# A change to a kernel

A Trainium2 kernel in Tile for eight cores. Each change is traced through the code before it is run; then its result is given, and at the end why.

## The inputs

From the reference program:

~~~python
kernel_name = 'mk_adj_resnorm_d1_adj_r2_8c29f2'
_drawn_inputs = setup_float32
def setup_float32(seed: int=0):
    np.random.seed(seed)
    _w = jnp.asarray
    def _rec_inputs():
        import jax
        import jax.numpy as jnp
        _gk = jax.random.key(0)
        x = -0.000929 + 1 * jax.random.normal(jax.random.fold_in(_gk, 1), (1354, 128), jnp.float32)
        _a = jax.random.bernoulli(jax.random.fold_in(_gk, 2), 0.00295421, (1354, 1354))
        _af = _a.astype(jnp.float32)
        adj = _af
        return (x, adj)
    x, adj = _rec_inputs()
    def _L0_gnn_setup():
        import jax, jax.numpy as jnp
        import numpy as np
        N = 4096
        F_IN = 128
        FILTERS = 128
        EDGE_PROB = 0.004
        key = jax.random.key(0)
        k_x, k_a, k_w1, k_w2, k_w3 = jax.random.split(key, 5)
        x = jax.random.normal(k_x, (N, F_IN), dtype=jnp.float32)
        A = (jax.random.uniform(k_a, (N, N)) < EDGE_PROB).astype(jnp.float32)
        scale = 1.0 / np.sqrt(F_IN)
        W1 = jax.random.normal(k_w1, (F_IN, FILTERS), dtype=jnp.float32) * scale
        W2 = jax.random.normal(k_w2, (F_IN, FILTERS), dtype=jnp.float32) * scale
        W3 = jax.random.normal(k_w3, (F_IN, FILTERS), dtype=jnp.float32) * scale
        return {'x': x, 'A': A, 'W1': W1, 'W2': W2, 'W3': W3}
    _L0_gnn_all = _L0_gnn_setup()
    _L0_gnn_in = {k: v for k, v in _L0_gnn_all.items() if k in ('W1', 'W2', 'W3')}
    del _L0_gnn_all
    return {'x': x, 'adj': adj, 'L0_gnn_W1': _L0_gnn_in['W1'], 'L0_gnn_W2': _L0_gnn_in['W2'], 'L0_gnn_W3': _L0_gnn_in['W3']}
def setup_float32(seed=0):
    import zlib
    import numpy as np
    out = dict(_drawn_inputs(seed))
    spreads = {}
    factors = {}
    for name, (base, spread) in spreads.items():
        noise = np.random.default_rng([zlib.crc32(name.encode()), seed]).standard_normal(out[name].shape)
        drawn = base * np.exp(spread * noise) if base else spread * noise
        out[name] = jnp.asarray(drawn.astype(out[name].dtype))
    for name, factor in factors.items():
        out[name] = (out[name] * factor).astype(out[name].dtype)
    return out
def setup_inputs():
    return {k: jnp.asarray(v).astype(jnp.bfloat16) for k, v in setup_float32(0).items()}
~~~

## The kernel

This version passes the check below.

~~~python
import concourse.bass as bass
from concourse import mybir
N, F, C = 1354, 128, 8
J = (6, 5)
Q = (15, 16)
R = (Q[0] * J[0], Q[1] * J[1])
START = (0, N - C * R[1])
K = (START[1] // J[0], C * Q[1])
OFF = (0, 128)
W = 256
H = (0, 64, F)
BF = mybir.dt.bfloat16
FP = mybir.dt.float32
PSUM = bass.MemoryType.PSUM
GROUPS = [list(range(C))]
LOCAL = 13
def input_shard_spec():
    return {}
def kernel(tc, ins, outs):
    nc = tc.nc
    x, adj = ins["x"], ins["adj"]
    w = [ins["L0_gnn_W%d" % i] for i in (1, 2, 3)]
    out = outs[0]
    ACT = mybir.ActivationFunctionType
    ALU = mybir.AluOpType
    EN = mybir.EngineType
    AX = mybir.AxisListType
    def rows(src, c):
        return src[START[c]:START[c] + C * R[c], :]
    with (
        tc.sbuf_pool(name="sb", bufs=1) as sb,
        tc.tile_pool(name="pa", bufs=1, space=PSUM) as pa,
    ):
        wz = sb.tile([128, 512], BF, name="wz")
        ar = [sb.tile([R[t], N], BF, name="ar%d" % t) for t in range(2)]
        xs = [sb.tile([C * Q[c], J[c], F], BF, name="xs%d" % c) for c in range(2)]
        sel = [sb.tile([C * Q[c], Q[c]], BF, name="sel%d" % c) for c in range(2)]
        wt = [sb.tile([F, F], BF, name="w%d" % i) for i in range(3)]
        wc = [sb.tile([F, F], BF, name="wc%d" % i) for i in range(3)]
        at = [sb.tile([128, J[c], W], BF, name="at%d" % c) for c in range(2)]
        xt = [sb.tile([F, 128], BF, name="xt%d" % t) for t in range(2)]
        yp = [[sb.tile([R[t], H[h + 1] - H[h]], BF, name="yp%d_%d" % (t, h)) for h in range(2)] for t in range(2)]
        gp = [[sb.tile([C * Q[t], J[t], H[h + 1] - H[h]], BF, name="gp%d_%d" % (t, h)) for h in range(2)]
              for t in range(2)]
        gat = [[[sb.tile([C * Q[t], J[t], H[h + 1] - H[h]], BF, name="g%d_%d_%d" % (s, t, h)) for h in range(2)]
                for t in range(2)] for s in range(2)]
        y = [[[sb.tile([R[t], H[h + 1] - H[h]], BF, name="y%d_%d_%d" % (s, t, h)) for h in range(2)]
              for t in range(2)] for s in range(2)]
        yo = [sb.tile([R[t], F], BF, name="yo%d" % t) for t in range(2)]
        go = [sb.tile([C * Q[t], J[t], F], BF, name="go%d" % t) for t in range(2)]
        def tiles(src, c):
            return rows(src, c).rearrange("(m k) f -> m k f", k=J[c])
        nc.scalar.dma_start(out=xs[0][:], in_=tiles(x, 0))
        nc.scalar.dma_start(out=xs[1][:], in_=tiles(x, 1))
        nc.scalar.dma_start(out=wt[2][:], in_=w[2][:, :])
        pid = nc.sync.partition_id()
        base = [nc.s_assert_within(pid * R[t], 0, (C - 1) * R[t]) for t in range(2)]
        def own(src, t):
            return rows(src, t)[bass.ds(base[t], R[t]), :]
        cut = 128 * J[0]
        nc.sync.dma_start(out=ar[0][:, 0:cut], in_=own(adj, 0)[:, 0:cut])
        nc.sync.dma_start(out=ar[0][:, cut:N], in_=own(adj, 0)[:, cut:N])
        nc.sync.dma_start(out=ar[1][:], in_=own(adj, 1))
        ident = sb.tile([128, 128], BF, name="ident")
        nc.gpsimd.memset(ident[:], 0.0)
        masked = nc.gpsimd.affine_select(
            out=ident[:], in_=ident[:], compare_op=ALU.not_equal, fill=1.0, base=0,
            pattern=[[-1, 128]], channel_multiplier=1)
        pads = []
        for t in range(2):
            for u in range(2):
                pads.append(nc.gpsimd.memset(at[t][:, :, OFF[u] + R[u] - R[u] % 2:OFF[u] + 128], 0.0))
            pads.append(nc.gpsimd.memset(xt[t][:, R[t] - R[t] % 2:128], 0.0))
        w2_load = nc.gpsimd.dma_start(out=wt[1][:], in_=w[1][:, :])
        w1_load = nc.gpsimd.dma_start(out=wt[0][:], in_=w[0][:, :])
        chain = [masked] + pads + [w2_load, w1_load]
        for sooner, later in zip(chain, chain[1:]):
            tc.add_manual_dep(later.ins, sooner.ins.name, mybir.DependencyInfo(
                mybir.DependencyClass.NoSync, mybir.DependencyReason.SCHED_ONLY), reason="needed in this order")
        ws = [sb.tile([F, 1], FP, name="ws%d" % i) for i in range(3)]
        def minus_mean(i):
            wj = sb.tile([F, F], BF, name="wj%d" % i)
            nc.vector.tensor_scalar(wj[:], wt[i][:], -1.0 / F, None, op0=ALU.mult, op1=ALU.add, accum_out=ws[i][:])
        def center(i):
            nc.vector.tensor_scalar(wc[i][:], wt[i][:], ws[i][:], 1.0 / 3, op0=ALU.add, op1=ALU.mult)
        pwarm = pa.tile([128, 512], FP, name="f")
        def warm(n, width=128):
            for _ in range(n):
                nc.tensor.matmul(pwarm[:, 0:width], wz[:, 0:128], wz[:, 0:width], start=True, stop=True)
        shared = [gp[t][h][:] for h in range(2) for t in range(2)] + [gat[s][t][h][:] for s in range(2) for t in range(2) for h in range(2)] + [go[t][:] for t in range(2)]
        with (
            tc.manual_schedule(engines={EN.PE, EN.DVE, EN.Activation}),
            tc.collective(replica_groups=GROUPS, sems=len(shared), shared_outs=shared) as cc,
        ):
            def bcast(sem, dst, src, pattern, held=None, **sizes):
                inc = cc.remote_dma_broadcast_einops(
                    dst, src, remote_sem=cc.sems[sem], local_sem=cc.sems[LOCAL], repeat=pattern, sizes=sizes)
                sources.append(src)
                earlier, trigger = trigger_of.get(0), cc.last_trigger
                trigger_of[0] = trigger
                if earlier is not None:
                    tc.add_manual_dep(trigger.ins, earlier.ins.name, mybir.DependencyInfo(
                        mybir.DependencyClass.NoSync, mybir.DependencyReason.SCHED_ONLY), reason="pieces leave in this order")
                if held is not None:
                    held.append((inc, dst, trigger))
                    if len(held) < 2:
                        return trigger
                    wait = cc.wait_inc(cc.sems[sem], sum(i for i, _, _ in held), acquire=[d for _, d, _ in held])
                    for _, _, e in held:
                        tc.declare_no_dep(wait.ins, e.ins, reason="the arrival count covers the own rows")
                    return trigger
                wait = cc.wait_inc(cc.sems[sem], inc, acquire=[dst])
                tc.declare_no_dep(wait.ins, trigger.ins, reason="the arrival count covers the own rows")
                if sem >= 11:
                    tc.add_manual_dep(wait.ins, trigger.ins.name, mybir.DependencyInfo(
                        mybir.DependencyClass.NoSync, mybir.DependencyReason.SCHED_ONLY), reason="the send comes first")
                return trigger
            sent = {}
            trigger_of = {}
            sources = []
            def arrived(reader, key):
                tc.declare_no_dep(reader.ins, sent[key].ins, reason="the arrival count covers the own rows")
            def send(s, t, h):
                sent[s, t, h] = bcast(3 + 4 * s + 2 * t + h, gat[s][t][h][:], y[s][t][h][:],
                      "R (q k) f -> S (R q) k f", k=J[t])
            def columns(t, c, k):
                k0 = START[c] + k
                return ar[t][:, k0:k0 + 127 * J[c] + 1:J[c]]
            def turn(t, c, k0, k1, p, copy, between=()):
                n = R[t]
                for k in range(k0, k1):
                    nc.tensor.transpose(p[:, k - k0, 0:n], columns(t, c, k), ident[:n, :n])
                    for step in between:
                        step()
                    between = ()
                copy(at[c][:, k0:k1, OFF[t]:OFF[t] + n], p[:, 0:k1 - k0, 0:n])
            def bank(name):
                return pa.tile([128, 6, 128], BF, name=name)
            def own_features(t):
                p = pa.tile([128, J[t], Q[t]], FP, name="bc"[t])
                for k in range(J[t]):
                    nc.tensor.matmul(p[:, k, :], xs[t][:, k, :], sel[t][:], start=True, stop=True)
                copy = nc.vector.tensor_copy if t else nc.scalar.copy
                copy(xt[t][:, 0:R[t]].rearrange("f (q k) -> f k q", k=J[t]), p[:])
            held = []
            def share(t, h):
                sent["p", t, h] = bcast((t, 2)[h], gp[t][h][:], yp[t][h][:], "R (q k) f -> S (R q) k f",
                                        held=held if h else None, k=J[t])
            def third(t):
                p = pa.tile([128, F], FP, name="de"[t])
                if t == 0:
                    nc.tensor.matmul(p[:], xt[t][:], wt[2][:], start=True, stop=False)
                    nc.tensor.matmul(p[:], xt[t][:], low[:].to_broadcast([F, F]), start=False, stop=True)
                    for h in range(2):
                        nc.scalar.activation(yp[t][h][:], p[0:R[t], H[h]:H[h + 1]], ACT.Copy, scale=1.0 / 3)
                    share(0, 0)
                    return
                nc.tensor.matmul(p[:], xt[t][:], wc[2][:], start=True, stop=True)
                nc.scalar.copy(yp[t][0][:], p[0:R[t], H[0]:H[1]])
                share(1, 0)
                share(0, 1)
                def rest():
                    nc.vector.tensor_copy(yp[t][1][:], p[0:R[t], H[1]:H[2]])
                    share(1, 1)
                return rest
            def product(s, p, order, done, open_groups):
                for c, h, t, *ks in order:
                    f = slice(H[h], H[h + 1])
                    if c == 3:
                        nc.tensor.matmul(p(t, h), xt[t][:], wc[1][:, f], start=False, stop=False)
                        continue
                    for k in range(*(ks or (J[c],))):
                        if s == 0:
                            g, key = gp[c][h][0:K[c], k, :], ("p", c, h)
                        else:
                            g, key = gat[s - 1][c][h][0:K[c], k, :], (s - 1, c, h)
                        mm = nc.tensor.matmul(p(t, h), at[c][0:K[c], k, OFF[t]:OFF[t] + 128], g,
                                              start=not open_groups and c == 0 and k == 0,
                                              stop=(c == 1 and (s < 2 or h == 1) and k == J[c] - 1))
                        arrived(mm, key)
                    if c == 1 and k == J[c] - 1:
                        done(t, h)
            def piece(s, p):
                def leave(t, h):
                    nc.scalar.copy(y[s][t][h][:], p[h][t][0:R[t], :])
                    send(s, t, h)
                return leave
            nc.vector.memset(wz[:], 0.0)
            vid = nc.vector.partition_id()
            junk = sb.tile([128, 1], FP, name="junk")
            nc.vector.memset(junk[:], 1.0)
            nc.scalar.activation(junk[:], junk[:], ACT.Abs_reciprocal_sqrt)
            for c in range(2):
                first = nc.s_assert_within(vid * Q[c], 0, (C - 1) * Q[c])
                nc.vector.tensor_copy(sel[c][:], ident[0:C * Q[c], bass.ds(first, Q[c])])
            level = sb.tile([128, 128], BF, name="level")
            nc.vector.tensor_scalar(level[:], ident[:], -1.0 / F, None, op0=ALU.add)
            low = sb.tile([F, 1], BF, name="low")
            least = sb.tile([F, F], BF, name="least")
            nc.vector.tensor_scalar(least[:], wt[2][:], -1.0 / F, None, op0=ALU.mult, op1=ALU.add, accum_out=low[:])
            warm(5, 512)
            own_features(0)
            warm(1, 512)
            nc.vector.tensor_copy(ws[2][:], low[:])
            own_features(1)
            center(2)
            third(0)
            pf = [pa.tile([128, F], FP, name="gh"[t]) for t in range(2)]
            def residual(t):
                nc.tensor.matmul(pf[t][:], xt[t][:], level[:], start=True, stop=False)
            dve, act = nc.vector.tensor_copy, nc.scalar.copy
            turn(0, 0, 0, 3, bank("a"), dve)
            later = []
            turn(0, 0, 3, 6, bank("b"), act, between=[lambda: later.append(third(1))])
            later[0]()
            turn(0, 1, 0, 3, bank("c"), act)
            minus_mean(1)
            turn(0, 1, 3, 5, bank("f"), dve)
            for h in range(2):
                f = slice(H[h], H[h + 1])
                after = nc.gpsimd.tensor_scalar(wc[1][:, f], wt[1][:, f], ws[1][:], 1.0 / 3, op0=ALU.add, op1=ALU.mult)
                tc.add_manual_dep(after.ins, trigger_of[0].ins.name, mybir.DependencyInfo(
                    mybir.DependencyClass.NoSync, mybir.DependencyReason.SCHED_ONLY), reason="pieces leave in this order")
                trigger_of[0] = after
            turn(1, 0, 0, 3, bank("d"), dve)
            turn(1, 0, 3, 6, bank("e"), act)
            turn(1, 1, 0, 3, bank("a"), dve)
            turn(1, 1, 3, 5, bank("b"), act)
            minus_mean(0)
            center(0)
            p1 = [[pa.tile([128, H[h + 1] - H[h]], FP, name=n) for n in names] for h, names in enumerate(("cd", "fe"))]
            product(0, lambda t, h: p1[h][t][:],
                    [(0, 0, 0), (1, 0, 0, 0, 4), (3, 0, 0), (1, 0, 0, 4, 5), (0, 0, 1), (3, 0, 1), (1, 0, 1),
                     (0, 1, 0), (3, 1, 0), (1, 1, 0), (0, 1, 1), (3, 1, 1), (1, 1, 1)], piece(0, p1), False)
            p2 = [[pa.tile([128, H[h + 1] - H[h]], FP, name=n) for n in names] for h, names in enumerate(("ab", "cd"))]
            for h in range(2):
                for t in range(2):
                    nc.tensor.matmul(p2[h][t][:], xt[t][:], wc[0][:, H[h]:H[h + 1]],
                                     start=True, stop=False)
            product(1, lambda t, h: p2[h][t][:],
                    [(0, 0, 0), (0, 0, 1, 0, 5), (1, 0, 0), (0, 0, 1, 5, 6), (1, 0, 1),
                     (0, 1, 0), (0, 1, 1, 0, 4), (1, 1, 0), (0, 1, 1, 4, 6), (1, 1, 1)], piece(1, p2), True)
            residual(0)
            residual(1)
            def finish(t, h):
                if h == 0:
                    return
                n = R[t]
                sq = sb.tile([n, F], BF, name="sq%d" % t)
                ss = sb.tile([n, 1], FP, name="ss%d" % t)
                nc.scalar.activation(sq[:], pf[t][0:n, :], ACT.Square, scale=F ** -0.5, accum_out=ss[:])
                nc.scalar.activation(ss[:], ss[:], ACT.Abs_reciprocal_sqrt, bias=1e-5)
                nc.vector.tensor_tensor(yo[t][0:n, :], pf[t][0:n, :], ss[:].to_broadcast([n, F]), op=ALU.mult)
                sent[t] = bcast(11 + t, go[t][:], yo[t][:], "R (q k) f -> S (R q) k f", k=J[t])
            product(2, lambda t, h: pf[t][:, H[h]:H[h + 1]],
                    [(0, 0, 0), (0, 0, 1), (1, 0, 1), (1, 0, 0, 0, 4),
                     (0, 1, 1), (1, 0, 0, 4, 5), (1, 1, 1), (0, 1, 0), (1, 1, 0)], finish, True)
            cc.wait_inc(cc.sems[LOCAL], len(sources) * nc.gpsimd.remote_dma_broadcast_local_sem_inc,
                        acquire_for_writing=sources, block_collective=True)
        for c in (1, 0):
            dst = out[START[c]:START[c] + K[c] * J[c], :].rearrange("(m k) f -> m k f", k=J[c])
            store = nc.sync.dma_start(out=dst, in_=go[c][0:K[c]])
            tc.declare_no_dep(store.ins, sent[c].ins, reason="the arrival count covers the own rows")
            tc.add_manual_dep(store.ins, sent[c].ins.name, mybir.DependencyInfo(
                mybir.DependencyClass.NoSync, mybir.DependencyReason.SCHED_ONLY), reason="the send comes first")
~~~

## The check

Each version is built for the chip and then run in the instruction-level simulator with its race detector on. The run must end, and the outputs must be finite and agree with the reference within bounds. A version can fail by a data race, a semaphore race, a deadlock, NaN or inf, wrong values, a read of memory that it has not written, or a refusal by the build. The simulator fills memory that was never written with NaN and refuses most reads of bytes that still belong to an earlier tile. Tile gives a tile its slot at its first write; tiles of one tag take their slots in the order in which the code first writes them, while other ready work may be reordered; a deadlock over slots is found when the kernel is built.

## Change 1, to the kernel above

~~~diff
--- before.py
+++ after.py
@@ -83,7 +83,11 @@
             nc.vector.tensor_scalar(wj[:], wt[i][:], -1.0 / F, None, op0=ALU.mult, op1=ALU.add, accum_out=ws[i][:])
         def center(i):
             nc.vector.tensor_scalar(wc[i][:], wt[i][:], ws[i][:], 1.0 / 3, op0=ALU.add, op1=ALU.mult)
-        pwarm = pa.tile([128, 512], FP, name="f")
+        counts = {}
+        def psum(shape, dtype, place):
+            counts[place] = counts.get(place, -1) + 1
+            return pa.tile(shape, dtype, name="%s%d" % (place, counts[place]), offset=2048 * "abcdefgh".index(place))
+        pwarm = psum([128, 512], FP, "f")
         def warm(n, width=128):
             for _ in range(n):
                 nc.tensor.matmul(pwarm[:, 0:width], wz[:, 0:128], wz[:, 0:width], start=True, stop=True)
@@ -116,6 +120,7 @@
                         mybir.DependencyClass.NoSync, mybir.DependencyReason.SCHED_ONLY), reason="the send comes first")
                 return trigger
             sent = {}
+            early = []
             trigger_of = {}
             sources = []
             def arrived(reader, key):
@@ -135,9 +140,9 @@
                     between = ()
                 copy(at[c][:, k0:k1, OFF[t]:OFF[t] + n], p[:, 0:k1 - k0, 0:n])
             def bank(name):
-                return pa.tile([128, 6, 128], BF, name=name)
+                return psum([128, 6, 128], BF, name)
             def own_features(t):
-                p = pa.tile([128, J[t], Q[t]], FP, name="bc"[t])
+                p = psum([128, J[t], Q[t]], FP, "bc"[t])
                 for k in range(J[t]):
                     nc.tensor.matmul(p[:, k, :], xs[t][:, k, :], sel[t][:], start=True, stop=True)
                 copy = nc.vector.tensor_copy if t else nc.scalar.copy
@@ -147,7 +152,7 @@
                 sent["p", t, h] = bcast((t, 2)[h], gp[t][h][:], yp[t][h][:], "R (q k) f -> S (R q) k f",
                                         held=held if h else None, k=J[t])
             def third(t):
-                p = pa.tile([128, F], FP, name="de"[t])
+                p = psum([128, F], FP, "de"[t])
                 if t == 0:
                     nc.tensor.matmul(p[:], xt[t][:], wt[2][:], start=True, stop=False)
                     nc.tensor.matmul(p[:], xt[t][:], low[:].to_broadcast([F, F]), start=False, stop=True)
@@ -176,8 +181,10 @@
                             g, key = gat[s - 1][c][h][0:K[c], k, :], (s - 1, c, h)
                         mm = nc.tensor.matmul(p(t, h), at[c][0:K[c], k, OFF[t]:OFF[t] + 128], g,
                                               start=not open_groups and c == 0 and k == 0,
-                                              stop=(c == 1 and (s < 2 or h == 1) and k == J[c] - 1))
+                                              stop=(c == 1 and k == J[c] - 1))
                         arrived(mm, key)
+                        for reader in early:
+                            tc.declare_no_dep(mm.ins, reader.ins, reason="the other half of the features")
                     if c == 1 and k == J[c] - 1:
                         done(t, h)
             def piece(s, p):
@@ -205,9 +212,10 @@
             own_features(1)
             center(2)
             third(0)
-            pf = [pa.tile([128, F], FP, name="gh"[t]) for t in range(2)]
+            pf = [psum([128, 2, 512], FP, "ge"[t]) for t in range(2)]
             def residual(t):
-                nc.tensor.matmul(pf[t][:], xt[t][:], level[:], start=True, stop=False)
+                for h in range(2):
+                    nc.tensor.matmul(pf[t][:, h, 0:H[1]], xt[t][:], level[:, H[h]:H[h + 1]], start=True, stop=False)
             dve, act = nc.vector.tensor_copy, nc.scalar.copy
             turn(0, 0, 0, 3, bank("a"), dve)
             later = []
@@ -228,11 +236,11 @@
             turn(1, 1, 3, 5, bank("b"), act)
             minus_mean(0)
             center(0)
-            p1 = [[pa.tile([128, H[h + 1] - H[h]], FP, name=n) for n in names] for h, names in enumerate(("cd", "fe"))]
+            p1 = [[psum([128, H[h + 1] - H[h]], FP, n) for n in names] for h, names in enumerate(("cd", "fe"))]
             product(0, lambda t, h: p1[h][t][:],
                     [(0, 0, 0), (1, 0, 0, 0, 4), (3, 0, 0), (1, 0, 0, 4, 5), (0, 0, 1), (3, 0, 1), (1, 0, 1),
                      (0, 1, 0), (3, 1, 0), (1, 1, 0), (0, 1, 1), (3, 1, 1), (1, 1, 1)], piece(0, p1), False)
-            p2 = [[pa.tile([128, H[h + 1] - H[h]], FP, name=n) for n in names] for h, names in enumerate(("ab", "cd"))]
+            p2 = [[psum([128, H[h + 1] - H[h]], FP, n) for n in names] for h, names in enumerate(("ab", "cd"))]
             for h in range(2):
                 for t in range(2):
                     nc.tensor.matmul(p2[h][t][:], xt[t][:], wc[0][:, H[h]:H[h + 1]],
@@ -243,18 +251,22 @@
             residual(0)
             residual(1)
             def finish(t, h):
+                n = R[t]
+                sq = sb.tile([n, H[1] + 1], BF, name="sq%d%d" % (t, h))
+                ss = sb.tile([n, 1], FP, name="ss%d%d" % (t, h))
                 if h == 0:
+                    early.append(nc.scalar.activation(sq[:, 0:H[1]], pf[t][0:n, 0, 0:H[1]], ACT.Square, accum_out=ss[:]))
+                    early.append(nc.vector.tensor_scalar(
+                        pf[t][0:n, 1, H[1]:H[1] + 1], ss[:], F * 1e-5, 0.5, op0=ALU.add, op1=ALU.pow))
                     return
-                n = R[t]
-                sq = sb.tile([n, F], BF, name="sq%d" % t)
-                ss = sb.tile([n, 1], FP, name="ss%d" % t)
-                nc.scalar.activation(sq[:], pf[t][0:n, :], ACT.Square, scale=F ** -0.5, accum_out=ss[:])
-                nc.scalar.activation(ss[:], ss[:], ACT.Abs_reciprocal_sqrt, bias=1e-5)
-                nc.vector.tensor_tensor(yo[t][0:n, :], pf[t][0:n, :], ss[:].to_broadcast([n, F]), op=ALU.mult)
+                nc.scalar.activation(sq[:], pf[t][0:n, 1, 0:H[1] + 1], ACT.Square, scale=F ** -0.5, accum_out=ss[:])
+                nc.scalar.activation(ss[:], ss[:], ACT.Abs_reciprocal_sqrt)
+                nc.vector.tensor_tensor(yo[t][0:n, :].rearrange("n (h f) -> n h f", h=2), pf[t][0:n, :, 0:H[1]],
+                                        ss[:].unsqueeze(2).to_broadcast([n, 2, H[1]]), op=ALU.mult)
                 sent[t] = bcast(11 + t, go[t][:], yo[t][:], "R (q k) f -> S (R q) k f", k=J[t])
-            product(2, lambda t, h: pf[t][:, H[h]:H[h + 1]],
-                    [(0, 0, 0), (0, 0, 1), (1, 0, 1), (1, 0, 0, 0, 4),
-                     (0, 1, 1), (1, 0, 0, 4, 5), (1, 1, 1), (0, 1, 0), (1, 1, 0)], finish, True)
+            product(2, lambda t, h: pf[t][:, h, 0:H[1]],
+                    [(0, 0, 0), (0, 0, 1), (1, 0, 1), (1, 0, 0),
+                     (0, 1, 1), (1, 1, 1), (0, 1, 0), (1, 1, 0)], finish, True)
             cc.wait_inc(cc.sems[LOCAL], len(sources) * nc.gpsimd.remote_dma_broadcast_local_sem_inc,
                         acquire_for_writing=sources, block_collective=True)
         for c in (1, 0):
~~~

### Trace

1. The diff, in order.
 - `psum(shape, dtype, place)` replaces `pa.tile(name=...)`: each tile gets its own name, at byte `2048 * index` of a bank a to h.
 - `early = []` is new. It is read in `product` and filled in `finish`.
 - `bank`, `own_features` and `third` go through `psum`, with shapes unchanged.
 - `product`: `stop` loses `(s < 2 or h == 1)`, and every matmul is declared independent of every instruction in `early`.
 - `pf[t]` becomes `[128, 2, 512]` FP, at g for t=0 and e for t=1. `residual` issues one matmul per half.
 - `p1` and `p2` keep their banks.
 - `finish` gains work at h=0: a Square with accumulator, then a DVE `tensor_scalar` into `pf[t][0:n, 1, 64:65]`. At h=1 it squares 65 columns.
 - The last `product` addresses `pf[t][:, h, 0:64]`, and its order is merged slightly.

2. Banks. One `[128, 2, 512]` FP tile is 2·512·4 = 4096 bytes per partition. `pf[0]` starts at 6·2048 and covers banks 6 and 7 (g, h). `pf[1]` starts at 4·2048 and covers banks 4 and 5 (e, f). The end of `pf[0]` is 16384 bytes, which is the PSUM limit. Half h therefore lies alone in bank 6+h for t=0 and 4+h for t=1.

3. Does `pf[1]` overwrite live data in e or f? The other tenants are `pwarm` (f), `third(1)` (e), `bank("f")`, `bank("e")`, and `p1[1]` at "fe". All are written before `residual(1)`, which follows `product(1, ...)`. The readers of `p1[1]` are the `nc.scalar.copy(y[0][t][1]...)` calls, and their sends feed the gathers that `product(1, ...)` consumes. `pf[1]` is created before `third(1)` makes its e tile, but the slot comes at the first write, and that is `residual(1)`. No single tag imposes an order between them. The builder's exact treatment of `offset=` is not printed. On order of use, this overlap closes.

4. Banks c and d are reused by `p2[1]` after `p1[0]`, as in the old code. A first write of `p2[1]` waits for the copies of `p1[0]`, which do not depend on `p2`. No cycle appears there.

5. Accumulation flags. `residual(t)` writes h=0 with `start=True` in one bank and h=1 with `start=True` in the next. The Trainium skill's PSUM page says a first matmul clears bits over its 2 KiB bank and its quadrants only, so the second start does not disturb the first half. The last `product` runs with `open_groups` True, so `start` is False. `stop` falls at c=1, k=4 for each half. In every order entry, c=0 of a half precedes c=1 of that half: (0,0,1) then (1,0,1); (0,0,0) then (1,0,0); (0,1,1) then (1,1,1); (0,1,0) then (1,1,0). This closes.

6. Arithmetic. Half 0 gives ss = Σx². DVE writes (ss + 128e-5)^0.5 to column 64 of the other half's bank. The second Square scales by 128^-0.5, so its sum over 65 columns is Σ_h1 x²/128 + (Σ_h0 x² + 128e-5)/128 = mean square + 1e-5. `Abs_reciprocal_sqrt` with no bias then matches the old formula. The formula is right provided that column is intact.

7. Operand legality. The new DVE write is FP at one 4-byte column, and its input `ss` is in SBUF. ACT reads PSUM. `tensor_tensor` has one PSUM tensor input and a broadcast SBUF scalar, with output viewed `n (h f)`, shapes `[n, 2, 64]`. `sq` has 65 columns, and the h=0 call uses 64 of them. All columns 0 to 64 of half 1 have writers before the second Square. SBUF growth is under 1 KiB, so no sum is needed.

8. Ordering of the new DVE write. In the last `product` the trips are:
 - (0,0,0): six matmuls into bank 6.
 - (0,0,1), (1,0,1): eleven into bank 4. `done(1, 0)` then issues ACT Square (bank 4) and DVE `tensor_scalar` into **bank 5**, column 64. `early` has 2 entries.
 - (1,0,0): five into bank 6. `done(0, 0)` issues Square on bank 6 and a DVE write into **bank 7**. `early` has 4.
 - (0,1,1): six into **bank 5**, columns 0 to 63, rows 0 to 127.
 - (1,1,1): five into bank 5; then (0,1,0) and (1,1,0) into **bank 7**.
 
 Is the bank 5 matmul ordered with the bank 5 DVE write? Normally the same-bank tracking would order them. But `for reader in early: tc.declare_no_dep(mm.ins, reader.ins, reason="the other half of the features")` covers both list members, and the second is a writer in the very bank the following matmuls use. The reason is true of the Square (bank 4) and untrue of the `tensor_scalar` (bank 5).

9. Could another path order them? The (0,1,1) matmuls need `gat[1][0][1]`, sent after the ACT copy of `y[1][0][1]`. That copy is issued on ACT before any `finish`, so arrival says nothing about the Square or the DVE write. PE order gives only (1,0,1) before (0,1,1). The DVE write waits for the Square, which waits for (1,0,1), so it sits after (1,0,1) and has no relation to (0,1,1). The second Square waits on both sides, which orders neither against the other. The suspicion stays open.

10. Does disjointness of columns save it? The PSUM page says any two engines among TensorE, ScalarE and VectorE on one bank × quadrant at once collide, disjoint columns included, and that a colliding VectorE write is mostly dropped. The DVE rows 0 to n−1 (n = 90 or 80) share quadrants with the 128-row matmul output. Timing also brings them close: between them PE has only five 64-column matmuls, while the other side is a Square followed by a DVE start. Bank 7 repeats the pattern with eleven matmuls between.

11. Remaining places. `ss%d%d` and `sq%d%d` are separate per half, and ACT to DVE to ACT on column 64 keeps its dependencies. `tensor_tensor` reads both halves after all matmuls of its t, through `ss`. The waits and sends at 11+t are unchanged, as are the `sources` count and the store.

12. Weighing. Slots, flags, the formula and the shapes close. The certain structural fault is step 8: bank 5, then bank 7, written by DVE and PE with the ordering explicitly removed and no other chain. The bytes are disjoint, so detection rests on the bank rule, which the check names under data races. Wrong values from a dropped column would come later. The forecast is a PSUM bank conflict between the `tensor_scalar` and the h=1 matmuls.

Verdict before the run: it fails with a data race (chance of passing: 24 in 100).

### Result

The version failed with a data race.

~~~text
concourse.bass_interp.WorkerRaceCondition: Worker process crashed during simulation: 1 (exit code 1), 2 (exit code 1), 3 (exit code 1), 7 (exit code 1), 8 (exit code 1)
Worker 1 raised bass_rust.PsumBankConflict: PSUM bank conflict (core 0): DVE WRITE(e0_219) and the earlier PE WRITE(e0_219) both use PSUM bank 5, partitions 0-31, and nothing orders them: the earlier instruction is PE instruction #340 and engine DVE is only synchronized with PE instructions through #318. Two engines may not access one 2048-byte PSUM bank within the same 32-partition quadrant at the same time, reads included and whether or not their bytes overlap (here partitions 0-127 on PE and 0-79 on DVE): the bank is one single-ported RAM per partition and the hardware does not arbitrate. O [cut]
Prior Instruction I-441 :  PE Matmult out=[dt.float32@e0_219_set+512:[[1024, 128], [1, 64]]] in=[dt.bfloat16@g1_0_1_130_set+320:[[384, 119], [1, 64]], dt.bfloat16@at0_113_set+1408:[[1536, 119], [1, 128]]] start_tensor_calc=False stop_tensor_calc=False tile_size=(128, 128) tile_position=(0, 0) ldweights=False  layer=timed_kernel
Current Instruction I-426 : DVE TensorScalarPtr wait:S[Activation_88]>=18 out=[dt.float32@e0_219_set+576:[[1024, 80], [1, 1]]] in=[dt.float32@ss10_424_set:[[1, 80], [1, 1]], 0.00128, 0.5] op0=AluOpType.add reverse0=False op1=AluOpType.pow reverse1=False apply_transpose=False is_tensor_scalar_addr=False is_scalar_tensor_tensor=False is_tensor_tensor_scan=False negate_second_output=False  update:S[DVE_88]++1 layer=timed_kernel
Prior Instruction Traceback:
File "kernel.py", line 267, in kernel
product(2, lambda t, h: pf[t][:, h, 0:H[1]],
~~~

## Trying a fix

Step 8 found it: bank 5 of `e0_219` takes PE #340, I-441, at +512 and DVE I-426 at +576, column 64; DVE is synchronized only through #318. The message is cut after "O". The partial sum gets a home outside PSUM, for both t: `ss` and the `bias` operand.

~~~diff
--- before.py
+++ after.py
@@ -251,15 +251,16 @@
             residual(0)
             residual(1)
+            partial = {}
             def finish(t, h):
                 n = R[t]
-                sq = sb.tile([n, H[1] + 1], BF, name="sq%d%d" % (t, h))
+                sq = sb.tile([n, H[1]], BF, name="sq%d%d" % (t, h))
                 ss = sb.tile([n, 1], FP, name="ss%d%d" % (t, h))
                 if h == 0:
                     early.append(nc.scalar.activation(sq[:, 0:H[1]], pf[t][0:n, 0, 0:H[1]], ACT.Square, accum_out=ss[:]))
-                    early.append(nc.vector.tensor_scalar(
-                        pf[t][0:n, 1, H[1]:H[1] + 1], ss[:], F * 1e-5, 0.5, op0=ALU.add, op1=ALU.pow))
+                    partial[t] = sb.tile([n, 1], FP, name="partial%d" % t)
+                    nc.vector.tensor_scalar(partial[t][:], ss[:], 1.0 / F, 1e-5, op0=ALU.mult, op1=ALU.add)
                     return
-                nc.scalar.activation(sq[:], pf[t][0:n, 1, 0:H[1] + 1], ACT.Square, scale=F ** -0.5, accum_out=ss[:])
-                nc.scalar.activation(ss[:], ss[:], ACT.Abs_reciprocal_sqrt)
+                nc.scalar.activation(sq[:], pf[t][0:n, 1, 0:H[1]], ACT.Square, scale=F ** -0.5, accum_out=ss[:])
+                nc.scalar.activation(ss[:], ss[:], ACT.Abs_reciprocal_sqrt, bias=partial[t][:])
                 nc.vector.tensor_tensor(yo[t][0:n, :].rearrange("n (h f) -> n h f", h=2), pf[t][0:n, :, 0:H[1]],
                                         ss[:].unsqueeze(2).to_broadcast([n, 2, H[1]]), op=ALU.mult)
~~~

`early` now holds only the Squares of half 0, in banks 4 and 6, while every later matmul of that tile writes bank 5 or 7, so the remaining declarations are true. Both halves still sum to the mean square plus 1e-5. The new SBUF tiles cost little. The risks are the per-partition `bias` operand and a fault in the placement of the overlapping PSUM tiles that the race hid; both look small. Chance of passing: 86 in 100.

The patched version passed the check.

The pass confirms that without the DVE write into PSUM the declarations over `early`, now two Squares, stand, and that `bias=partial[t][:]` gives right values; the patched version was not run on a chip. This cures the fault: no matmul waits longer, and the early Square of half 0 still may overlap the matmuls of half 1. It gives up the sum folded in through column 64. The same write for t=0, in bank 7, went with it. No part of the patch was run alone.

## Why change 1 failed

The message and the Trainium skill's PSUM page give the rule: two engines may not touch one bank × 32-partition quadrant at once, even at disjoint bytes. Before the change `finish` returned at h=0 and no `declare_no_dep` covered its readers, so Tile's same-bank dependency ordered PE with the reads of `pf`. The change put the DVE write of column 64 into `early`, and the declaration in `product` took away the dependency between that write and the matmuls of half 1 in its bank.

A chip would be harmed if the accesses overlap: the page reports error 1004 and mostly dropped VectorE writes. Such an overlap was not run.

The trace in hindsight. Steps 8 and 9 decided it and hold. One clause of step 12 is false: the check as printed names data races but no bank rule; that a bank conflict is reported as a race comes from the message. Recounted: 6 + 5 = 11 matmuls into bank 4, five between (1,0,1) and (0,1,1), eleven before (0,1,0), and 90 and 80 rows all hold.

Step 3 rested on the unprinted treatment of `offset=`. Overlapping tiles placed by offset keep the program order of their first writes, each waiting for the last use of the earlier tiles on its bytes, so its conclusion holds. The patched version keeps both `pf` tiles in their places and passes. Step 8 also named the bank 7 pair for t=0, which the message does not show.

To carry over. When a `declare_no_dep` covers a list of instructions, check each member's access, writes included, by PSUM bank and quadrant against the other engine's. A reason that fits the reads in the list may not fit a write added to it, and disjoint columns do not help. Where bank and quadrant are shared, the declaration is safe only if something else orders the two accesses.
